# A change to a kernel

A Trainium2 kernel in raw Bass. Each change is traced through the code before it is run; then its result is given, and at the end why.

## The inputs

From the reference program:

~~~python
kernel_name = 'mk_prb_d1_jaxref_r4_85c1eb'
~~~

The reference program's inputs, by name, type and shape:

~~~text
L0_attn_x: float32 [4, 512, 512]
L0_attn_w_in: float32 [512, 2320]
L0_attn_conv_w: float32 [1280, 4]
L0_attn_conv_b: float32 [1280]
L0_attn_dt_bias: float32 [16]
L0_attn_A_log: float32 [16]
L0_attn_D: float32 [16]
L0_attn_norm_w: float32 [1024]
L0_attn_w_out: float32 [1024, 512]
L0_ffn_W1: float32 [2048, 512]
L0_ffn_W2: float32 [512, 2048]
L0_ffn_W3: float32 [2048, 512]
~~~

## The kernel

This version passes the check below. Parts that the changes do not touch are left out, as marked.

~~~python
import numpy as np
import concourse.bass as bass
from concourse import mybir
from contextlib import ExitStack
FP32, FP16, BF16, I32 = mybir.dt.float32, mybir.dt.float16, mybir.dt.bfloat16, mybir.dt.int32
ALU, ACT, AX = mybir.AluOpType, mybir.ActivationFunctionType, mybir.AxisListType
P = 128
NB, L, D = 4, 512, 512
KD = D // P
E, NH, HD, NS = 1024, 16, 64, 128
QE = E // P
CONV = E + 2 * NS
MC, MZ = CONV // P, E // P
TAPS = 4
NC = L // P
HF = 2048
JF = HF // P
EPS = 1e-5
HID = 2.0 ** -24
XS = 1024.0
NT = MC + MZ + 2 * JF
PARTS, W2R = 5, 4
AHEAD = 3
FREE_BANK = 3
DT = 2 * E + 2 * NS
B_TILE, C_TILE = QE, QE + 1
CONV_ORDER = [B_TILE, C_TILE] + list(range(QE))
G0 = 4
N_FRONT = MC + MZ
G1_PIECES = ((4, 8), (8, 12), (12, 16), (16, 18))
RING = (("1", 0), ("3", 0), ("1", 1), ("3", 1), ("1", 2), ("3", 2), ("1", 3), ("3", 3))
NRING = 5
RING_AT = {key: n for n, key in enumerate(RING)}
KC = 4
RAWS = 6
RAW_LEAD = 8
FIRST = ("B G1Q C C0 G1S C1 Z0 DT C2 KA0 Z1 KA1 C3 Z2 K0 SUM KA2 C4 Z3 K1 KA3 C5 Z4 K2 C6 Z5 K3 KS WOL C7 E0 Z6 Z7 "
         "F0 F1 F2 F3 A0").split()
SPLITS = {0: (3,), 3: (4, 5, 6)}
FRONT = "CZCCZCZCZCZCPCZCZCPZ"
FIRST_AT = ([("WOQ", q, q // 2 + 1) for q in range(8)] + [("WOS", 0, 6)] +
            [("WOH", q, at) for q, at in enumerate((7, 7, 8, 8, 9, 10, 11, 12))] +
            [("XL", 0, 15), ("HL", 0, 28), ("W2S", 0, 29)] +
            [("F", m, at) for m, at in enumerate((2, 4, 6, 8, 10, 12, 14, 16, 18, 20, 22, 24), 4)] +
            [("H", j, 30 + j) for j in range(JF)])
STEP_FIRST = {"T": (3, 8, 17, 26), "E": (None, 7, 14, 22), "X": (4, 11, 18, 29), "Y": (7, 14, 22, 32), "N": (9, 16, 24, 34), "Q": (9, 16, 24, 34),
              "V": (11, 18, 26, 36), "W": (14, 20, 28, 38)}
PREP_FIRST = {"LN": 28}
STEP_AT = {
    "T": (3, 7, 17, 26),
    "X": (3, 11, 18, 29),
    "S": (6, 12, 20, 27),
    "R": (8, 16, 24, 35),
    "E": (None, 6, 14, 22),
    "Y": (6, 14, 22, 32),
    "N": (8, 16, 24, 34),
    "Q": (8, 16, 24, 34),
    "V": (10, 18, 26, 36),
    "W": (12, 20, 28, 38),
}
PREP_AT = {"LN": 35, "XT": 40, "DT": 41, "SUM": 48}
def first_front():
    tokens = []
    for t in FIRST:
        head = t if t in ("G1S", "G1Q", "KS") or not t[-1].isdigit() else t[:-1]
        i = 0 if head == t else int(t[-1])
        tokens.append(("C", B_TILE) if t == "B" else ("C", C_TILE) if t == "C" else (head, i))
    return tokens
# ... lines 69 to 91 left out
    for at, _, item in sorted(steps):
# ... lines 93 to 96 left out
WEIGHTS, EVICTED = ("C", "Z", "A", "U"), ("C", "Z", "A", "U", "H")
SCHEDULES = [make_schedule(b) for b in range(NB)]
STREAMS = [[key for key in s if key[0] in WEIGHTS] for s in SCHEDULES]
POS = [{key: n for n, key in enumerate(s)} for s in STREAMS]
LAST = SCHEDULES[NB - 1]
assert all(s == STREAMS[1] for s in STREAMS[1:])
def make_evictions():
    order = [(b, key) for b, s in enumerate(SCHEDULES) for key in s if key[0] in EVICTED]
    return {k: n for n, k in enumerate(order)}
EVICTION = make_evictions()
def make_banks(b):
    users = [key for key in SCHEDULES[b] if key[0] in WEIGHTS + ("F",)]
    return {key: ((4 + n, None) if n < 2 else ((n - 2) % 3, users[n - 3] if n >= 5 else None))
            for n, key in enumerate(users)}
BANKS = [make_banks(b) for b in range(NB)]
def make_tanhs(b):
    stream, keys = STREAMS[b], []
    for n, key in enumerate(stream):
        keys += [key] * (key[0] in "ZA") + [stream[n - 1]] * (n > 0 and stream[n - 1][0] == "C")
    return keys
TANH_KEYS = [make_tanhs(b) for b in range(NB)]
TANH = [{key: n for n, key in enumerate(keys)} for keys in TANH_KEYS]
NTANH = len(TANH[0])
C_ORDER = {i: n for n, i in enumerate(CONV_ORDER)}
def splits_at(p):
    if p < max(SPLITS):
        return SPLITS.get(p, ())
    return SPLITS.get(p, (p + AHEAD,) if p + AHEAD < NT else ())
class Signal:
    def __init__(self, sem, per_batch, start):
        self.sem, self.per_batch, self.start = sem, per_batch, start
    def at(self, nb, i):
        assert nb * self.per_batch + self.start + i >= 0
        return nb * self.per_batch + (self.start + i + 1)
class Steps:
    def __init__(self, sem):
        self.sem, self.n = sem, 0
    def step(self, ins):
        ins.then_inc(self.sem, 1)
        self.n += 1
        return self.n
def build(nc, x, w_in, w_dt, w1, w3, w2, w_out, conv_w, conv_b, dt_bias, a_log, d_cols, norm_w, consts, out):
    w2_mid = nc.dram_tensor("w2_mid", (P, JF, D), FP32, kind="Internal").ap()
    w2_parts = nc.dram_tensor("w2_parts", (JF, P, 2 * D), FP16, kind="Internal").ap()
    w_parts = nc.dram_tensor("w_parts", (NT, P, 2 * KD * P), FP16, kind="Internal").ap()
    cs_rows = nc.dram_tensor("cs_rows", (NB, NC, NH, P), FP32, kind="Internal").ap()
    ecs_rows = nc.dram_tensor("ecs_rows", (NB, NC, NH, P), FP32, kind="Internal").ap()
    ctx = ExitStack()
    with ctx:
        def sb(name, shape, dt=FP32):
            return ctx.enter_context(nc.sbuf_tensor(name, shape, dt))
        def sem(name):
            return ctx.enter_context(nc.semaphore(name))
# ... lines 150 to 158 left out
        dtb, nega, dcol, nw = sb("dtb", [P, NH]), sb("nega", [P, NH]), sb("dcol", [P, QE]), sb("nw", [P, QE])
# ... lines 160 to 170 left out
        used = [0]
        def view(words, dt=FP32):
            a = arena[:, used[0]:used[0] + words]
            used[0] += words
            return a if dt == FP32 else a.bitcast(dt)
        def cut(v, n):
            return v.rearrange("p (a b) -> p a b", a=n)
        def at(start, words):
            return arena[:, start:start + words]
        hid_at = used[0]
        hid_hi, hid_lo = cut(view(JF * L // 2, FP16), JF), cut(view(JF * L // 2, FP16), JF)
        XT = cut(view(MC * L), MC)
        gz = cut(view(MZ * L), MZ)
        csbc_at = used[0]
        csbc, Eb = cut(view(NH * P), NH), cut(view(NH * P), NH)
        Xdt_at = used[0]
        Xdt, Xdec, ecsb, state, t1, XD, y = (view(E) for _ in range(7))
        Bs, Gm = view(P), view(P)
# ... lines 189 to 204 left out
        w2s_at = used[0]
        w2s = [cut(view(D, FP16), 2) for _ in range(W2R)]
        xraw_at = used[0]
        xraw = cut(view(NC * D), NC)
        racc_at = used[0]
        racc = cut(view(NC * D), NC)
        xr_at = used[0]
        xr = [view(D) for _ in range(2)]
        W4 = NC * NH
        dr, de, du, dl, dm, dtv, av, cs_s, dec, tot = (view(W4) for _ in range(10))
        csT, ecsT = view(L)[0:NH, :], view(L)[0:NH, :]
        st = cut(view(NC * 6), NC)
        mv = cut(view(NC * 2), NC)
        lv, lr, lt, lm = (view(NC) for _ in range(4))
        rstd, nmr, rp1, nmr_cur, rp1_cur = (view(NC) for _ in range(5))
        assert used[0] <= arena_words
        TILE = KD * P
        CHUNK = 4 * TILE
        staged = at(hid_at, 2 * G0 * TILE + 8 * TILE).rearrange("p (n c) -> p n c", c=TILE)
# ... lines 224 to 237 left out
        def front_raw(p):
            return raw[p] if p < 2 else staged[:, p - 2, :].rearrange("p (k m) -> p k m", k=KD)
        def raw_tile(p):
            return front_raw(p) if p < N_FRONT else raws[(p - N_FRONT) % RAWS]
        ps = ctx.enter_context(nc.psum_tensor("ps", [P, 8 * L], FP32))
        def bank(i, n=1):
            return ps[:, i * L:(i + n) * L]
# ... lines 245 to 257 left out
        d_xraw, d_cst, d_csbc, d_ecsb, d_out = sem("d_xraw"), sem("d_cst"), sem("d_csbc"), sem("d_ecsb"), sem("d_out")
# ... lines 259 to 270 left out
        def signal(name, per_batch, start=0):
            signals.append(Signal(sem(name), per_batch, start))
            return signals[-1]
# ... lines 274 to 289 left out
        pe_diag = signal("pe_diag", NC, 1)
        pe_tot = signal("pe_tot", NC)
        pe_mean = signal("pe_mean", NC)
        pe_wout = signal("pe_wout", NC, 1)
        gm_ok = signal("gm_ok", NC)
        xdt_ok = signal("xdt_ok", NC)
        bs_ok = signal("bs_ok", NC)
        xd_ok = signal("xd_ok", NC)
        xdec_ok = signal("xdec_ok", NC - 1)
        emin_ok = signal("emin_ok", NC, 1)
        eexp_ok = signal("eexp_ok", NC)
        m_ok = signal("m_ok", NC)
        t1_ok = signal("t1_ok", NC - 1, 1)
        t2_ok = signal("t2_ok", NC - 1)
        state0_ok = signal("state0_ok", 1)
        sdec_ok = signal("sdec_ok", NC - 2)
        state_ok = signal("state_ok", NC - 2)
        diag_read = signal("diag_read", NC, 1)
        ygate_ok = signal("ygate_ok", NC)
        sq_ok = signal("sq_ok", NC)
# ... lines 310 to 328 left out
        sums_ok = signal("sums_ok", 1)
# ... lines 330 to 332 left out
        N_PAR = 6
        def evicted(b, key):
            return evac.at(0, EVICTION[b, key])
        def weight_tile(key):
            kind, i = key
            return w1[i] if kind == "A" else w3[i]
        def group(p):
            return IN0 if p < G0 else IN1 if p < N_FRONT else W13
        def tile_bank(b, key):
            return bank(BANKS[b][key][0])
        def out_bank(c):
            return (bank(FREE_BANK), bank(FREE_BANK)) if c < NC - 1 else (bank(5), bank(5))
        block = ctx.enter_context(nc.Block())
        def load_raw(sp, p):
            q = p - N_FRONT
            if q >= RAWS:
                sp.wait_ge(w_lo.sem, w_lo.at(0, p - RAWS))
            elif q < 2:
                sp.wait_ge(w_lo.sem, w_lo.at(0, q))
            sp.dma_start(raws[q % RAWS].rearrange("p k m -> p (k m)"), weight_tile(STREAMS[0][p])).then_inc(d_raw[q % RAWS], 16)
        def load_w2_raw(sp, k):
            sp.wait_ge(w_lo.sem, w_lo.at(0, k + 3 if k % 2 == 0 else k + 10))
            sp.dma_start(w2_pair[k].rearrange("p (n d) -> p n d", n=2),
                         w2[2 * k:2 * k + 2].rearrange("n p d -> p n d")).then_inc(d_w2r[k], 16)
        def load_h(sp, j):
            if j >= W2R:
                sp.wait_ge(h_done, j - W2R + 1)
            sp.dma_start(h_raw[j % W2R], w2_mid[:, j, :]).then_inc(d_h[j % W2R], 16)
        def store_parts(sp, p):
            sp.wait_ge(w_lo.sem, w_lo.at(0, p))
            sp.dma_start(w_parts[POS[1][STREAMS[0][p]]], parts[p % PARTS]).then_inc(d_wst[p % PARTS], 16)
        def load_parts(sp, g):
            sp.wait_ge(tile_done.sem, tile_done.at(0, g - PARTS))
            if g < NT + PARTS:
                first = POS[0][STREAMS[1][g - NT]]
                sp.wait_ge(d_wst[g % PARTS], (NT // PARTS) * 16)
                sp.wait_ge(d_wst[first % PARTS], (first // PARTS + 1) * 16)
            sp.dma_start(parts[g % PARTS], w_parts[g % NT]).then_inc(d_parts[g % PARTS], 16)
        def load_w2(sp, b, j):
            sp.wait_ge(w2_used.sem, w2_used.at(b, j - W2R))
            sp.dma_start(w2s[j % W2R], w2_parts[j].rearrange("p (a d) -> p a d", a=2)).then_inc(d_w2s[j % W2R], 16)
        def load_ring(sp, n):
            what, k = RING[n]
            if n >= NRING:
                before, kb = RING[n - NRING]
                if before == "1":
                    sp.wait_ge(k_act, kb + 1)
                else:
                    sp.wait_ge(k_pool, 4 * (kb + 1))
            src = {"1": w1, "3": w3}[what]
            sp.dma_start(ring[n % NRING].rearrange("p (n c) -> p n c", n=4),
                         src[4 * k:4 * k + 4].rearrange("n p c -> p n c")).then_inc(d_ring[n % NRING], 16)
        @block.sync
        def _(sp):
# ... lines 387 to 400 left out
            for b in range(NB):
                for kind, i in SCHEDULES[b]:
# ... lines 403 to 411 left out
                        if NT <= g < NB * NT:
                            load_parts(sp, g)
                    if kind == "K":
                        for n in range(NRING + 2 * i, min(NRING + 2 * i + 2, len(RING))):
                            load_ring(sp, n)
                    elif kind == "F":
                        sp.wait_ge(f_out_ok, i + 1)
                        sp.dma_start(w2_mid[i * 8:(i + 1) * 8].rearrange("a j d -> (a j) d"), w2m[i % 2]).then_inc(d_mid[i % 2], 16)
                    elif kind == "HL":
                        sp.wait_ge(emin_ok.sem, emin_ok.at(0, NC - 1))
                        for s in range(2):
                            sp.wait_ge(d_mid[s], 16 * (JF // 2))
                        for j in range(W2R):
                            load_h(sp, j)
                    elif kind == "H":
                        if i + W2R < JF:
                            load_h(sp, i + W2R)
                        sp.wait_ge(evac.sem, evicted(0, (kind, i)))
                        sp.dma_start(w2_parts[i].rearrange("p (a d) -> p a d", a=2), w2s[i % W2R]).then_inc(d_w2st[i % W2R], 16)
# ... lines 431 to 434 left out
                    elif kind == "XL":
                        if b == 0:
                            sp.wait_ge(wo_l, QE)
                        sp.wait_ge(pe_xt.sem, pe_xt.at(b, NC - 1))
                        sp.dma_start(xraw, x[b + 1].rearrange("(t p) d -> p t d", p=P)).then_inc(d_xraw, 16)
# ... lines 440 to 451 left out
        def three(out_ap, lhs, rhs, n):
            for i in range(n):
                for s, (a, c) in enumerate(((0, 0), (0, 1), (1, 0))):
                    ins = nc.tensor.matmul(out_ap, lhs(i, a), rhs(i, c), start=(i == 0 and s == 0),
                                           stop=(i == n - 1 and s == 2))
            return ins
        def xt_bank(nb, t):
            return bank((6, 7, 5, 6)[t] if nb == 1 else 4 + t)
        def pe_transposes(pe, nb, quarters=range(NC)):
            for t in quarters:
# ... lines 462 to 469 left out
                for k in range(KD):
                    ins = nc.tensor.transpose(xt_bank(nb, t)[:, k * P:(k + 1) * P], xraw[:, t, k * P:(k + 1) * P], ident)
                ins.then_inc(pe_xt.sem, 1)
        def pe_dt_proj(pe, nb):
            if nb == 0:
                pe.wait_ge(wdt_l, 1)
            pe.wait_ge(xl_ok.sem, xl_ok.at(nb, NC - 1))
            xs, ws = (xh, xl), (wdt_hi, wdt_lo)
            for t in range(NC):
                ins = three(bank(6)[:, t * NH:(t + 1) * NH], lambda k, a: xs[a][:, k, t * P:(t + 1) * P],
                            lambda k, c: ws[c][:, k, :], KD)
            ins.then_inc(pe_dt.sem, 1)
        def pe_cumsums(pe, nb):
            pe.wait_ge(dt_a.sem, dt_a.at(nb, 0))
            nc.tensor.matmul(bank(7)[:, 0:W4], tri_le, av, start=True, stop=True)
            nc.tensor.matmul(bank(7)[:, W4:2 * W4], tri_gt, av, start=True, stop=True)
            nc.tensor.matmul(bank(7)[:, 2 * W4:3 * W4], ones, av, start=True, stop=True).then_inc(pe_sums.sem, 1)
            for t in range(NC):
                ins = nc.tensor.matmul(bank(6)[0:NH, t * P:(t + 1) * P], av[:, t * NH:(t + 1) * NH], tri_le,
                                       start=True, stop=True)
            ins.then_inc(pe_cst.sem, 1)
        def pe_norm(pe, lo, hi, done):
            nc.tensor.matmul(bank(FREE_BANK)[:, 0:hi - lo], ones, row_sq[:, lo:hi], start=True, stop=True).then_inc(done, 1)
        @block.tensor
        def _(pe):
# ... lines 495 to 501 left out
            for b in range(NB):
# ... lines 503 to 516 left out
                def project(key):
                    p = POS[b][key]
                    if b == 0:
                        pe.wait_ge(w_lo.sem, w_lo.at(0, p))
                        if p == 0:
                            pe.wait_ge(xl_ok.sem, xl_ok.at(0, NC - 1))
                    else:
                        pe.wait_ge(d_parts[p % PARTS], ((b - 1) * (NT // PARTS) + p // PARTS + 1) * 16)
                    to = claim(key)
                    w = (part_hi[p % PARTS], part_lo[p % PARTS])
                    three(to, lambda k, a: w[a][:, k, :], lambda k, c: xs[c][:, k, :], KD).then_inc(tile_done.sem, 1)
                for kind, i in SCHEDULES[b]:
# ... lines 529 to 590 left out
                    elif kind == "S":
# ... lines 592 to 602 left out
                        if c < NC - 1:
                            pe.wait_ge(xdec_ok.sem, xdec_ok.at(b, c))
                            for h in range(2):
                                ins = nc.tensor.matmul(bank(4 + h), Bs, Xdec[:, h * L:(h + 1) * L], start=True, stop=True)
                            ins.then_inc(pe_state.sem, 1)
                    elif kind == "Y":
                        pe.wait_ge(m_ok.sem, m_ok.at(b, c))
                        if c > 0:
                            pe.wait_ge(t1_ok.sem, t1_ok.at(b, c - 1))
                        for h in range(NH):
                            r, q = HD * (h % 2), h // 2
                            ins = nc.tensor.matmul(bank(6, 2)[r:r + HD, q * P:(q + 1) * P], Xdt[:, h * HD:(h + 1) * HD],
                                                   Eb[:, h, :], start=True, stop=True)
                        ins.then_inc(pe_diag.sem, 1)
                    elif kind == "N":
                        pe.wait_ge(sq_ok.sem, sq_ok.at(b, c))
# ... lines 619 to 628 left out
                    elif kind == "W":
                        if b == 0 and c == 0:
                            pe.wait_ge(wo_l, QE)
                        pe.wait_ge(yl_ok.sem, yl_ok.at(b, c))
                        pe.wait_ge(mean_read.sem, mean_read.at(b, c))
                        ys = (yh, yl)
                        three(out_bank(c)[1], lambda q, a: ys[a][:, q, :], lambda q, d: wos[d][:, q, :], QE).then_inc(pe_wout.sem, 1)
                    elif kind == "G":
                        pe.wait_ge(hid_l.sem, hid_l.at(b, i))
# ... lines 638 to 642 left out
                        for t in (0, FREE_BANK, 1, 2):
# ... lines 644 to 647 left out
                            for s, (a, d) in enumerate(((0, 0), (0, 1), (1, 0))):
                                ins = nc.tensor.matmul(bank(t), hw[a][:, i, t * P:(t + 1) * P], w2s[i % W2R][:, d, :],
                                                       start=(i == 0 and s == 0), stop=(i == JF - 1 and s == 2),
                                                       skip_group_check=True)
                        ins.then_inc(w2_used.sem, 1)
                    elif kind == "XT":
                        pe.wait_ge(diag_read.sem, diag_read.at(b, NC - 1))
# ... lines 655 to 660 left out
        def act_xn(act, nb):
            act.wait_ge(ln_ok.sem, ln_ok.at(nb, 0))
            for t in range(NC):
                nc.scalar.activation(xraw[:, t, :], xraw[:, t, :], ACT.Identity, bias=nmr[:, t:t + 1],
                                     scale=rstd[:, t:t + 1]).then_inc(xn_ok.sem, 1)
        def act_xh(act, nb, quarters=range(NC)):
            for t in quarters:
                act.wait_ge(pe_xt.sem, pe_xt.at(nb, t))
                nc.scalar.activation(xh[:, :, t * P:(t + 1) * P], xt_bank(nb, t).rearrange("p (k n) -> p k n", k=KD),
                                     ACT.Copy, scale=XS).then_inc(xh_ok.sem, 1)
        def act_dt(act, steps, nb):
            act.wait_ge(dt_raw.sem, dt_raw.at(nb, 0))
            k = steps.step(nc.scalar.activation(de, dr, ACT.Abs))
            act.wait_ge(steps.sem, k)
            nc.scalar.activation(de, de, ACT.Exp, scale=-1.0).then_inc(dt_exp.sem, 1)
            act.wait_ge(dt_u.sem, dt_u.at(nb, 0))
            nc.scalar.activation(dl, du, ACT.Ln).then_inc(dt_ln.sem, 1)
        def act_sums(act, steps, nb):
            act.wait_ge(pe_sums.sem, pe_sums.at(nb, 0))
            nc.scalar.activation(cs_s, bank(7)[:, 0:W4], ACT.Copy)
            nc.scalar.activation(dec, bank(7)[:, W4:2 * W4], ACT.Exp)
            nc.scalar.activation(tot, bank(7)[:, 2 * W4:3 * W4], ACT.Exp).then_inc(sums_ok.sem, 1)
            act.wait_ge(pe_cst.sem, pe_cst.at(nb, 0))
            if nb > 0:
                act.wait_ge(d_cst, nb * 32)
            nc.scalar.activation(csT, bank(6)[0:NH, :], ACT.Copy).then_inc(cst_ok.sem, 1)
            nc.scalar.activation(ecsT, bank(6)[0:NH, :], ACT.Exp).then_inc(ecst_ok.sem, 1)
            act.wait_ge(cst_ok.sem, cst_ok.at(nb, 0))
            act.dma_start(cs_rows[nb].rearrange("c h l -> h c l"), csT.rearrange("h (c l) -> h c l", c=NC)).then_inc(d_cst, 16)
            act.wait_ge(ecst_ok.sem, ecst_ok.at(nb, 0))
            act.dma_start(ecs_rows[nb].rearrange("c h l -> h c l"), ecsT.rearrange("h (c l) -> h c l", c=NC)).then_inc(d_cst, 16)
        @block.scalar
        def _(act):
# ... lines 694 to 699 left out
            def square(junk, w, column, done):
                nc.scalar.activation(junk, w, ACT.Square, accum_out=row_sq[:, column:column + 1]).then_inc(done, 1)
# ... lines 702 to 712 left out
            nc.scalar.activation(xraw[:, NC - 1, :], xraw[:, NC - 1, :], ACT.Identity, bias=nmr[:, NC - 1:NC],
                                 scale=rstd[:, NC - 1:NC]).then_inc(xn_act, 1)
            def split_hi(p):
                if p < N_FRONT:
                    act.wait_ge(scale_g0 if p < G0 else scale_g1, 1)
                else:
                    act.wait_ge(d_raw[(p - N_FRONT) % RAWS], ((p - N_FRONT) // RAWS + 1) * 16)
                    act.wait_ge(scale_13, 1)
                act.wait_ge(tile_done.sem, tile_done.at(0, p - PARTS))
                if p >= PARTS:
                    act.wait_ge(d_wst[p % PARTS], (p // PARTS) * 16)
                n = group(p)
                nc.scalar.activation(part_hi[p % PARTS], raw_tile(p), ACT.Copy, scale=scl[:, n:n + 1]).then_inc(w_hi.sem, 1)
            act_xh(act, 0, (0, 1))
            split_hi(0)
            act_xh(act, 0, (2, 3))
            for p in range(1, AHEAD):
                split_hi(p)
            nc.scalar.activation(wdt_hi[:], wdt_raw, ACT.Copy, scale=scl[:, IN0:IN0 + 1]).then_inc(wdt_h, 1)
            act.wait_ge(d_par, 16 * N_PAR)
            nc.scalar.activation(nega[:], nega[:], ACT.Exp).then_inc(alog_e, 1)
            for k in range(2):
                act.wait_ge(d_g1[k], 16)
                act.wait_ge(sq_g0 if k == 0 else sq_g1, 3 if k == 0 else k)
                square(sq_act[0], staged[:, G1_PIECES[k][0] - 2:G1_PIECES[k][1] - 2, :].rearrange("p n c -> p (n c)"), SQ_G1 + k, sq_g1)
            for b in range(NB):
                def tanh_slot(key):
                    n = TANH[b][key]
                    if n < 2:
                        if b > 0:
                            act.wait_ge(evac.sem, evicted(b - 1, STREAMS[b - 1][NT - 1]))
                        return tb[n % 2]
                    kind, i = TANH_KEYS[b][n - 2]
                    if kind == "C":
                        act.wait_ge(xt_done.sem, xt_done.at(b, C_ORDER[i]))
                    else:
                        act.wait_ge(evac.sem, evicted(b, (kind, i)))
                    return tb[n % 2]
                def finish(key):
# ... lines 752 to 764 left out
                    elif kind in "ZA":
                        slot = tanh_slot(key)
                        act.wait_ge(tile_done.sem, tile_done.at(b, p))
                        nc.scalar.activation(slot, src, ACT.Tanh, scale=(f_half if kind == "Z" else f_13)[:, 0:1]).then_inc(tanh_ok.sem, 1)
                    else:
                        if i == 0:
                            act.wait_ge(w2_used.sem, w2_used.at(b, -1))
                        act.wait_ge(evac.sem, evicted(b, key))
                        nc.scalar.activation(hid_hi[:, i, :], hs[i % 2], ACT.Copy).then_inc(hid_h.sem, 1)
                    if p > 0 and STREAMS[b][p - 1][0] == "C":
                        last = STREAMS[b][p - 1]
# ... lines 776 to 778 left out
                for kind, i in SCHEDULES[b]:
# ... lines 780 to 800 left out
                    elif kind == "F":
# ... lines 802 to 809 left out
                        act.wait_ge(f_done, i + 1)
                        nc.scalar.activation(w2m[i % 2], tile_bank(0, (kind, i)), ACT.Copy).then_inc(f_out_ok, 1)
                    elif kind == "H":
                        act.wait_ge(h_done, i + 1)
# ... lines 814 to 816 left out
                        else:
                            act.wait_ge(w2_used.sem, w2_used.at(0, i - W2R))
                            act.wait_ge(d_w2st[i % W2R], 16 * (i // W2R))
                        nc.scalar.activation(w2s[i % W2R][:, 0, :], bank(4), ACT.Copy, scale=f_had[:, 0:1]).then_inc(had_hi, 1)
                    elif kind == "WOQ":
                        act.wait_ge(d_wo, 16)
# ... lines 823 to 826 left out
                    elif kind == "WOH":
                        act.wait_ge(scale_wo, 1)
                        nc.scalar.activation(wo_hi[:, i, :], wo_raw[:, i, :], ACT.Copy, scale=nws[:, i:i + 1]).then_inc(wo_h, 1)
                    elif kind == "E":
                        if b == 0 and c == 0:
                            act.wait_ge(k_pool, 4 * KC)
                            act.wait_ge(k_act, KC)
                        elif b == 1 and c == 0:
                            act.wait_ge(h_done, JF)
                        act.wait_ge(d_cst, (b + 1) * 32)
                        act.wait_ge(emin_ok.sem, emin_ok.at(b, c - 1))
                        act.dma_start(csbc.rearrange("p h l -> p (h l)"),
                                      cs_rows[b, c].rearrange("h l -> (h l)").partition_broadcast(P)).then_inc(d_csbc, 16)
                        if c > 0:
                            act.wait_ge(t1_ok.sem, t1_ok.at(b, c - 2))
                            for r in range(2):
                                act.dma_start(ecsb[HD * r:HD * r + HD, :].rearrange("p (q l) -> p q l", q=QE),
                                              ecs_rows[b, c].rearrange("(q r) l -> r q l", r=2)[r].partition_broadcast(HD)).then_inc(d_ecsb, 16)
                    elif kind == "T":
                        if b == 0 and c == 0:
                            act.wait_ge(k_sums, KC)
                        act.wait_ge(mamba_evac.sem, mamba_evac.at(b, max(c - 2, -1)))
                        act.dma_start(xr[c % 2], x[b, c * P:(c + 1) * P, :]).then_inc(d_xr[c % 2], 16)
                        act.wait_ge(pe_b.sem, pe_b.at(b, c))
                        nc.scalar.activation(Bs, bank(6)[:, 0:P], ACT.Copy).then_inc(bs_ok.sem, 1)
                    elif kind == "X":
                        act.wait_ge(emin_ok.sem, emin_ok.at(b, c))
                        nc.scalar.activation(Eb, Eb, ACT.Exp).then_inc(eexp_ok.sem, 1)
                    elif kind == "S":
                        if c == 0:
                            act.wait_ge(pe_state.sem, pe_state.at(b, 0))
                            nc.scalar.activation(state, bank(4, 2), ACT.Copy).then_inc(state0_ok.sem, 1)
                    elif kind == "Y":
                        act.wait_ge(ygate_ok.sem, ygate_ok.at(b, c))
                        nc.scalar.activation(t1, y, ACT.Square, accum_out=ssum).then_inc(sq_ok.sem, 1)
                    elif kind == "N":
                        act.wait_ge(yscl_ok.sem, yscl_ok.at(b, c))
                        act.wait_ge(pe_wout.sem, pe_wout.at(b, c - 1))
                        nc.scalar.activation(yh, y.rearrange("p (q l) -> p q l", q=QE), ACT.Copy, scale=yscl).then_inc(yh_ok.sem, 1)
                    elif kind == "LN":
                        act_xn(act, i)
# ... lines 868 to 904 left out
        def dve_xl(dve, nb, quarters=range(NC)):
            for t in quarters:
                dve.wait_ge(xh_ok.sem, xh_ok.at(nb, t))
                nc.vector.scalar_tensor_tensor(out=xl[:, :, t * P:(t + 1) * P], in0=xt_bank(nb, t).rearrange("p (k n) -> p k n", k=KD),
                                               scalar=XS, in1=xh[:, :, t * P:(t + 1) * P], op0=ALU.mult,
                                               op1=ALU.subtract).then_inc(xl_ok.sem, 1)
        def heads(v):
            return v.rearrange("p (c h) -> p c h", c=NC)
        def dve_dt(dve, steps, nb):
# ... lines 914 to 917 left out
            dve.wait_ge(dt_exp.sem, dt_exp.at(nb, 0))
            nc.vector.tensor_scalar(du, de, 1.0, None, ALU.add).then_inc(dt_u.sem, 1)
            dve.wait_ge(dt_u.sem, dt_u.at(nb, 0))
            k = steps.step(nc.vector.scalar_tensor_tensor(out=de, in0=du, scalar=-1.0, in1=de, op0=ALU.add, op1=ALU.subtract))
# ... lines 922 to 933 left out
        def _(dve):
            steps = Steps(dve_steps)
            nc.vector.memset(row_sq[:], 2.0 ** -60).then_inc(guards, 1)
            def to_scale(n, sums, op):
                v, h = total[:, n:n + 1], half[:, n:n + 1]
                k = steps.step(nc.vector.tensor_reduce(out=v, in_=sums, axis=AX.X, op=op))
                dve.wait_ge(steps.sem, k)
                k = steps.step(nc.vector.tensor_scalar(h.bitcast(I32), v.bitcast(I32), 1, 0x3F800000, ALU.logical_shift_right,
                                                       ALU.bitwise_and))
                dve.wait_ge(steps.sem, k)
                steps.step(nc.vector.tensor_scalar(scl[:, n:n + 1].bitcast(I32), h.bitcast(I32), -1, 204 << 23, ALU.mult, ALU.add))
                k = steps.step(nc.vector.tensor_scalar(inv[:, n:n + 1].bitcast(I32), h.bitcast(I32), 1, 50 << 23, ALU.mult, ALU.add))
                dve.wait_ge(steps.sem, k)
# ... lines 947 to 954 left out
            def split_lo(p):
                dve.wait_ge(w_hi.sem, w_hi.at(0, p))
                n = group(p)
                nc.vector.scalar_tensor_tensor(out=part_lo[p % PARTS], in0=raw_tile(p), scalar=scl[:, n:n + 1],
                                               in1=part_hi[p % PARTS], op0=ALU.mult, op1=ALU.subtract).then_inc(w_lo.sem, 1)
# ... lines 960 to 981 left out
            for b in range(NB):
                def silu_conv(key):
                    n = TANH[b][key]
                    dve.wait_ge(tanh_ok.sem, tanh_ok.at(b, n))
                    nc.vector.scalar_tensor_tensor(out=XT[:, key[1], :], in0=tb[n % 2], scalar=1.0,
                                                   in1=acc[C_ORDER[key[1]] % 2], op0=ALU.add,
                                                   op1=ALU.mult).then_inc(xt_done.sem, 1)
# ... lines 989 to 1027 left out
                for kind, i in SCHEDULES[b]:
# ... lines 1029 to 1064 left out
                    elif kind == "H":
                        dve.wait_ge(had_hi, i + 1)
                        nc.vector.scalar_tensor_tensor(out=w2s[i % W2R][:, 1, :], in0=bank(4), scalar=f_had[:, 0:1],
                                                       in1=w2s[i % W2R][:, 0, :], op0=ALU.mult, op1=ALU.subtract).then_inc(evac.sem, 1)
                    elif kind == "WOS":
                        dve.wait_ge(sum_wo, 1)
                        to_scale(WO, bank(FREE_BANK)[:, 0:9], ALU.add)
                        steps.step(nc.vector.tensor_copy(f_out[:], inv[:, WO:WO + 1]))
                        nc.vector.tensor_scalar(nws[:], nw[:], scl[:, WO:WO + 1], None, ALU.mult).then_inc(scale_wo, 1)
                    elif kind == "WOH":
                        dve.wait_ge(wo_h, i + 1)
                        nc.vector.scalar_tensor_tensor(out=wo_lo[:, i, :], in0=wo_raw[:, i, :], scalar=nws[:, i:i + 1],
                                                       in1=wo_hi[:, i, :], op0=ALU.mult, op1=ALU.subtract).then_inc(wo_l, 1)
                    elif kind == "T":
                        dve.wait_ge(pe_x.sem, pe_x.at(b, c))
                        nc.vector.tensor_tensor(Xdt.rearrange("p (h d) -> p h d", h=NH),
                                                bank(4, 2).rearrange("p (h d) -> p h d", h=NH),
                                                dtv[:, c * NH:(c + 1) * NH].unsqueeze(2).to_broadcast([P, NH, HD]),
                                                ALU.mult).then_inc(xdt_ok.sem, 1)
                        dve.wait_ge(pe_g.sem, pe_g.at(b, c))
                        nc.vector.tensor_tensor(Gm, bank(7)[:, 0:P], tri_le, ALU.mult).then_inc(gm_ok.sem, 1)
                    elif kind == "X":
                        dve.wait_ge(eexp_ok.sem, eexp_ok.at(b, c))
                        dve.wait_ge(gm_ok.sem, gm_ok.at(b, c))
                        nc.vector.tensor_tensor(Eb, Eb, Gm.unsqueeze(1).to_broadcast([P, NH, P]), ALU.mult).then_inc(m_ok.sem, 1)
                    elif kind == "S":
                        if c > 0:
                            dve.wait_ge(pe_off.sem, pe_off.at(b, c - 1))
                            dve.wait_ge(d_ecsb, (b * (NC - 1) + c) * 32)
                            nc.vector.tensor_tensor(t1, bank(6, 2), ecsb, ALU.mult).then_inc(t1_ok.sem, 1)
                    elif kind == "R":
                        if 0 < c < NC - 1:
                            dve.wait_ge(pe_state.sem, pe_state.at(b, c))
                            dve.wait_ge(sdec_ok.sem, sdec_ok.at(b, c - 1))
                            nc.vector.tensor_tensor(state, bank(4, 2), state, ALU.add).then_inc(state_ok.sem, 1)
                    elif kind == "Y":
                        dve.wait_ge(pe_diag.sem, pe_diag.at(b, c))
                        if c > 0:
                            dve.wait_ge(t2_ok.sem, t2_ok.at(b, c - 1))
                        else:
                            dve.wait_ge(xd_ok.sem, xd_ok.at(b, c))
                        nc.vector.tensor_tensor(y, bank(6, 2), XD, ALU.add).then_inc(diag_read.sem, 1)
                        dve.wait_ge(diag_read.sem, diag_read.at(b, c))
                        y3 = y.rearrange("p (q l) -> p q l", q=QE)
# ... lines 1109 to 1124 left out
                    elif kind == "V":
                        y3 = y.rearrange("p (q l) -> p q l", q=QE)
                        dve.wait_ge(yh_ok.sem, yh_ok.at(b, c))
                        nc.vector.scalar_tensor_tensor(out=yl, in0=y3, scalar=yscl, in1=yh, op0=ALU.mult,
                                                       op1=ALU.subtract).then_inc(yl_ok.sem, 1)
                        dve.wait_ge(pe_mean.sem, pe_mean.at(b, c))
                        nc.vector.tensor_scalar(nv, out_bank(c)[0][:, 1:2], EPS, None, ALU.add).then_inc(mean_read.sem, 1)
                        dve.wait_ge(mean_read.sem, mean_read.at(b, c))
                        rsqrt(dve, steps, nv, nr, ntmp, yhalf)
# ... lines 1134 to 1158 left out
        def _(pool):
            for b in range(NB):
                for kind, i in SCHEDULES[b]:
                    c = i
                    if kind == "U":
                        pool.wait_ge(hid_h.sem, hid_h.at(b, i))
                        nc.gpsimd.tensor_tensor(hid_lo[:, i, :], hs[i % 2], hid_hi[:, i, :], ALU.subtract).then_inc(hid_l.sem, 1)
                    elif kind == "KA":
                        n = RING_AT["3", i]
                        pool.wait_ge(d_ring[n % NRING], 16 * (n // NRING + 1))
                        if i >= 2:
                            pool.wait_ge(k_sums, i - 1)
                        for s in range(4):
                            piece = slice(s * TILE, (s + 1) * TILE)
                            nc.gpsimd.tensor_tensor(sq_pool[i % 2][:, piece], ring[n % NRING][:, piece], ring[n % NRING][:, piece],
                                                    ALU.mult).then_inc(k_pool, 1)
                    elif kind == "E":
                        pool.wait_ge(d_csbc, (b * NC + (c + 1)) * 16)
                        pool.wait_ge(sums_ok.sem, sums_ok.at(b, 0))
                        pool.wait_ge(pe_diag.sem, pe_diag.at(b, c - 1))
                        for h in range(NH):
                            ins = nc.gpsimd.tensor_scalar(Eb[:, h, :], csbc[:, h, :], cs_s[:, c * NH + h:c * NH + h + 1], 0.0,
                                                          ALU.subtract, ALU.min)
                        ins.then_inc(emin_ok.sem, 1)
                    elif kind == "T":
                        pool.wait_ge(xt_done.sem, xt_done.at(b, MC - 1))
                        pool.wait_ge(diag_read.sem, diag_read.at(b, c - 1))
                        for q in range(QE):
                            ins = nc.gpsimd.tensor_scalar(XD[:, q * P:(q + 1) * P], XT[:, q, c * P:(c + 1) * P], dcol[:, q:q + 1],
                                                          None, ALU.mult)
                        ins.then_inc(xd_ok.sem, 1)
                        if c < NC - 1:
                            pool.wait_ge(xdt_ok.sem, xdt_ok.at(b, c))
                            nc.gpsimd.tensor_tensor(Xdec.rearrange("p (h d) -> p h d", h=NH), Xdt.rearrange("p (h d) -> p h d", h=NH),
                                                    dec[:, c * NH:(c + 1) * NH].unsqueeze(2).to_broadcast([P, NH, HD]),
                                                    ALU.mult).then_inc(xdec_ok.sem, 1)
                    elif kind == "S" and c > 0:
                        pool.wait_ge(t1_ok.sem, t1_ok.at(b, c - 1))
                        pool.wait_ge(xd_ok.sem, xd_ok.at(b, c))
                        nc.gpsimd.tensor_tensor(XD, XD, t1, ALU.add).then_inc(t2_ok.sem, 1)
                        if c < NC - 1:
                            nc.gpsimd.tensor_tensor(state.rearrange("p (h d) -> p h d", h=NH), state.rearrange("p (h d) -> p h d", h=NH),
                                                    tot[:, c * NH:(c + 1) * NH].unsqueeze(2).to_broadcast([P, NH, HD]),
                                                    ALU.mult).then_inc(sdec_ok.sem, 1)
def constants():
    k = np.arange(P)
    signs = 1.0 - 2.0 * (np.array([[bin(a & c).count("1") for c in k] for a in k]) % 2)
    sixteen = np.kron(signs[:16, :16], np.eye(8))
    return np.concatenate([np.eye(P), k[:, None] <= k[None, :], k[:, None] > k[None, :],
                           np.ones((P, P)), signs, sixteen], axis=1).astype(np.float32)
def kernel(L0_attn_x, L0_attn_w_in, L0_attn_conv_w, L0_attn_conv_b, L0_attn_dt_bias, L0_attn_A_log, L0_attn_D,
# ... lines 1210 to 1214 left out
    def tiled(w, columns):
        return np.stack([w[:, col:col + P].reshape(KD, P, P).transpose(1, 0, 2).reshape(P, KD * P) for col in columns])
# ... lines 1217 to 1219 left out
    def shuffled(w):
        return w.reshape(JF, 8, 16, D).transpose(0, 2, 1, 3).reshape(HF, D).T
# ... lines 1222 to 1238 left out
    args = [nc.dram_tensor(n, a.shape, mybir.dt.from_np(a.dtype), kind="ExternalInput").ap() for n, a in arrays.items()]
    out = nc.dram_tensor("out", (NB, L, D), FP32, kind="ExternalOutput").ap()
# ... lines 1241 to 1244 left out
~~~

## The check

Each version is built for the chip and then run in the instruction-level simulator with its race detector on. The run must end, and the outputs must be finite and agree with the reference within bounds. A version can fail by a data race, a semaphore race, a deadlock, NaN or inf, wrong values, a read of memory that it has not written, or a refusal by the build. The simulator fills memory that was never written with NaN and refuses most reads of bytes that still belong to an earlier tile.

## Change 1, to the kernel above

~~~diff
--- before.py
+++ after.py
@@ -43,12 +43,13 @@
             [("XL", 0, 15), ("HL", 0, 28), ("W2S", 0, 29)] +
             [("F", m, at) for m, at in enumerate((2, 4, 6, 8, 10, 12, 14, 16, 18, 20, 22, 24), 4)] +
             [("H", j, 30 + j) for j in range(JF)])
-STEP_FIRST = {"T": (3, 8, 17, 26), "E": (None, 7, 14, 22), "X": (4, 11, 18, 29), "Y": (7, 14, 22, 32), "N": (9, 16, 24, 34), "Q": (9, 16, 24, 34),
+STEP_FIRST = {"T": (3, 8, 17, 26), "E": (None, 7, 14, 22), "X": (4, 11, 18, 29), "XB": (5, 12, 19, 30), "Y": (7, 14, 22, 32), "N": (9, 16, 24, 34), "Q": (9, 16, 24, 34),
               "V": (11, 18, 26, 36), "W": (14, 20, 28, 38)}
 PREP_FIRST = {"LN": 28}
 STEP_AT = {
     "T": (3, 7, 17, 26),
     "X": (3, 11, 18, 29),
+    "XB": (4, 12, 19, 30),
     "S": (6, 12, 20, 27),
     "R": (8, 16, 24, 35),
     "E": (None, 6, 14, 22),
@@ -211,7 +212,7 @@
         xr_at = used[0]
         xr = [view(D) for _ in range(2)]
         W4 = NC * NH
-        dr, de, du, dl, dm, dtv, av, cs_s, dec, tot = (view(W4) for _ in range(10))
+        dr, de, du, dl, dm, dtv, av, cs_neg, dec, tot = (view(W4) for _ in range(10))
         csT, ecsT = view(L)[0:NH, :], view(L)[0:NH, :]
         st = cut(view(NC * 6), NC)
         mv = cut(view(NC * 2), NC)
@@ -296,8 +297,7 @@
         bs_ok = signal("bs_ok", NC)
         xd_ok = signal("xd_ok", NC)
         xdec_ok = signal("xdec_ok", NC - 1)
-        emin_ok = signal("emin_ok", NC, 1)
-        eexp_ok = signal("eexp_ok", NC)
+        eexp_ok = signal("eexp_ok", NC * NH, NH)
         m_ok = signal("m_ok", NC)
         t1_ok = signal("t1_ok", NC - 1, 1)
         t2_ok = signal("t2_ok", NC - 1)
@@ -418,7 +418,7 @@
                         sp.wait_ge(f_out_ok, i + 1)
                         sp.dma_start(w2_mid[i * 8:(i + 1) * 8].rearrange("a j d -> (a j) d"), w2m[i % 2]).then_inc(d_mid[i % 2], 16)
                     elif kind == "HL":
-                        sp.wait_ge(emin_ok.sem, emin_ok.at(0, NC - 1))
+                        sp.wait_ge(eexp_ok.sem, eexp_ok.at(0, NC * NH - 1))
                         for s in range(2):
                             sp.wait_ge(d_mid[s], 16 * (JF // 2))
                         for j in range(W2R):
@@ -677,7 +677,7 @@
             nc.scalar.activation(dl, du, ACT.Ln).then_inc(dt_ln.sem, 1)
         def act_sums(act, steps, nb):
             act.wait_ge(pe_sums.sem, pe_sums.at(nb, 0))
-            nc.scalar.activation(cs_s, bank(7)[:, 0:W4], ACT.Copy)
+            nc.scalar.activation(cs_neg, bank(7)[:, 0:W4], ACT.Copy, scale=-1.0)
             nc.scalar.activation(dec, bank(7)[:, W4:2 * W4], ACT.Exp)
             nc.scalar.activation(tot, bank(7)[:, 2 * W4:3 * W4], ACT.Exp).then_inc(sums_ok.sem, 1)
             act.wait_ge(pe_cst.sem, pe_cst.at(nb, 0))
@@ -834,7 +834,7 @@
                         elif b == 1 and c == 0:
                             act.wait_ge(h_done, JF)
                         act.wait_ge(d_cst, (b + 1) * 32)
-                        act.wait_ge(emin_ok.sem, emin_ok.at(b, c - 1))
+                        act.wait_ge(eexp_ok.sem, eexp_ok.at(b, c * NH - 1))
                         act.dma_start(csbc.rearrange("p h l -> p (h l)"),
                                       cs_rows[b, c].rearrange("h l -> (h l)").partition_broadcast(P)).then_inc(d_csbc, 16)
                         if c > 0:
@@ -849,9 +849,15 @@
                         act.dma_start(xr[c % 2], x[b, c * P:(c + 1) * P, :]).then_inc(d_xr[c % 2], 16)
                         act.wait_ge(pe_b.sem, pe_b.at(b, c))
                         nc.scalar.activation(Bs, bank(6)[:, 0:P], ACT.Copy).then_inc(bs_ok.sem, 1)
-                    elif kind == "X":
-                        act.wait_ge(emin_ok.sem, emin_ok.at(b, c))
-                        nc.scalar.activation(Eb, Eb, ACT.Exp).then_inc(eexp_ok.sem, 1)
+                    elif kind in ("X", "XB"):
+                        if kind == "X":
+                            act.wait_ge(d_csbc, (b * NC + (c + 1)) * 16)
+                            act.wait_ge(sums_ok.sem, sums_ok.at(b, 0))
+                            act.wait_ge(pe_diag.sem, pe_diag.at(b, c - 1))
+                        first_head = 0 if kind == "X" else NH // 2
+                        for h in range(first_head, first_head + NH // 2):
+                            nc.scalar.activation(Eb[:, h, :], csbc[:, h, :], ACT.Exp,
+                                                 bias=cs_neg[:, c * NH + h:c * NH + h + 1]).then_inc(eexp_ok.sem, 1)
                     elif kind == "S":
                         if c == 0:
                             act.wait_ge(pe_state.sem, pe_state.at(b, 0))
@@ -1083,10 +1089,11 @@
                                                 ALU.mult).then_inc(xdt_ok.sem, 1)
                         dve.wait_ge(pe_g.sem, pe_g.at(b, c))
                         nc.vector.tensor_tensor(Gm, bank(7)[:, 0:P], tri_le, ALU.mult).then_inc(gm_ok.sem, 1)
-                    elif kind == "X":
-                        dve.wait_ge(eexp_ok.sem, eexp_ok.at(b, c))
+                    elif kind == "XB":
+                        dve.wait_ge(eexp_ok.sem, eexp_ok.at(b, (c + 1) * NH - 1))
                         dve.wait_ge(gm_ok.sem, gm_ok.at(b, c))
-                        nc.vector.tensor_tensor(Eb, Eb, Gm.unsqueeze(1).to_broadcast([P, NH, P]), ALU.mult).then_inc(m_ok.sem, 1)
+                        nc.vector.scalar_tensor_tensor(out=Eb, in0=Eb, scalar=1.0, in1=Gm.unsqueeze(1).to_broadcast([P, NH, P]), op0=ALU.min,
+                                                       op1=ALU.mult).then_inc(m_ok.sem, 1)
                     elif kind == "S":
                         if c > 0:
                             dve.wait_ge(pe_off.sem, pe_off.at(b, c - 1))
@@ -1172,21 +1179,11 @@
                             piece = slice(s * TILE, (s + 1) * TILE)
                             nc.gpsimd.tensor_tensor(sq_pool[i % 2][:, piece], ring[n % NRING][:, piece], ring[n % NRING][:, piece],
                                                     ALU.mult).then_inc(k_pool, 1)
-                    elif kind == "E":
-                        pool.wait_ge(d_csbc, (b * NC + (c + 1)) * 16)
-                        pool.wait_ge(sums_ok.sem, sums_ok.at(b, 0))
-                        pool.wait_ge(pe_diag.sem, pe_diag.at(b, c - 1))
-                        for h in range(NH):
-                            ins = nc.gpsimd.tensor_scalar(Eb[:, h, :], csbc[:, h, :], cs_s[:, c * NH + h:c * NH + h + 1], 0.0,
-                                                          ALU.subtract, ALU.min)
-                        ins.then_inc(emin_ok.sem, 1)
                     elif kind == "T":
                         pool.wait_ge(xt_done.sem, xt_done.at(b, MC - 1))
                         pool.wait_ge(diag_read.sem, diag_read.at(b, c - 1))
-                        for q in range(QE):
-                            ins = nc.gpsimd.tensor_scalar(XD[:, q * P:(q + 1) * P], XT[:, q, c * P:(c + 1) * P], dcol[:, q:q + 1],
-                                                          None, ALU.mult)
-                        ins.then_inc(xd_ok.sem, 1)
+                        nc.gpsimd.tensor_tensor(XD.rearrange("p (q l) -> p q l", q=QE), XT[:, 0:QE, c * P:(c + 1) * P],
+                                                dcol[:].unsqueeze(2).to_broadcast([P, QE, P]), ALU.mult).then_inc(xd_ok.sem, 1)
                         if c < NC - 1:
                             pool.wait_ge(xdt_ok.sem, xdt_ok.at(b, c))
                             nc.gpsimd.tensor_tensor(Xdec.rearrange("p (h d) -> p h d", h=NH), Xdt.rearrange("p (h d) -> p h d", h=NH),
~~~

### Trace

1. The diff in order.
   - The tables gain "XB" at (5, 12, 19, 30) in batch 0 and (4, 12, 19, 30) afterwards.
   - `cs_s` becomes `cs_neg`, one of the ten W4 views.
   - `emin_ok` goes, and `eexp_ok` becomes `signal("eexp_ok", NC * NH, NH)`.
   - The sync "HL" wait moves to `eexp_ok`.
   - `act_sums` writes the negated copy from bank 7.
   - The "E" guard on `csbc` moves to `eexp_ok`.
   - ScalarE X/XB does 8 + 8 head activations from `csbc` into `Eb`.
   - VectorE moves from "X" to "XB", with a min by 1 and then the product with `Gm`.
   - Pool loses "E", and its eight `XD` instructions become one broadcast product.

2. Names. `cs_neg` is written in `act_sums` and read only in X/XB. No printed line still uses `cs_s` or `emin_ok`. The view count is unchanged, so no space is added.

3. Semaphore arithmetic. `at` gives 64·nb + 16 + i + 1.
   - "E" for b=0, c=0 uses i=-1 and waits for 16, the start offset. For c=1, i=15 gives 32, which is 16 plus the first 16 heads. For b=1, c=0 the value is 80 = 16 + 64.
   - VectorE "XB" for c=0 waits for 32. For b=3, c=3 it waits for 192+16+64 = 272, exactly the total.
   - "HL" waits for at(0, 63) = 80, the last head of batch 0.
   
   The code that supplies start offsets is left out. `tile_done.at(0, p - PARTS)` already needs an offset of at least 5, since `at` asserts a nonnegative index, so offsets above 1 are in use. Only ScalarE issues the per-head increments.

4. Does the broadcast DMA overwrite `csbc` under a reader? "E"(1) sits at 7 or 6, after "XB"(0) at 5 or 4. "E"(2) at 14 follows "XB"(1) at 12, and "E"(3) at 22 follows "XB"(2) at 19. Each wait covers all 16 heads, and its increments come from earlier ScalarE instructions. The DMA wait therefore holds the overwrite without blocking itself.

5. Does X read finished bytes and write free ones? It waits `d_csbc` for (4b+c+1)·16, `sums_ok`, and `pe_diag.at(b, c - 1)`. The `cs_neg` write is two instructions before the `sums_ok` increment on ScalarE, whose queue the Trainium skill's PSUM page calls strict FIFO. `pe_diag` ends the reads of `Eb` by the previous Y, which itself followed `m_ok`. XB uses the same waits by queue position and touches heads 8 to 15. VectorE then waits for all heads, so no half-finished `Eb` is multiplied.

6. What did Pool lose with its "E" waits? T(0) reads `dec` with no direct `sums_ok` wait left. It does wait `xt_done.at(b, MC - 1)`. In batch 0, "SUM" stands before C7 in FIRST; the C7 tanh is a later ScalarE instruction, VectorE waits on its `tanh_ok`, and only then comes `xt_done`. Later batches run "SUM" in the previous batch. So `dec` and `tot` are ordered by that chain.

7. Pool's `pe_diag` wait also protected `Xdec` from overwrite under the state matmul. For c=1, T waits `diag_read.at(b, 0)`; VectorE raises that after `pe_diag`(0), and PE issued S(0)'s matmuls before Y(0)'s, MATMULs completing in order. The old `Xdec` is finished with. `XD` is covered by the same `diag_read`, since that instruction reads it.

8. Arena reuse at c=0, b=0. `ring` and the square buffers may alias `Eb` or `XD`; those views are left out. X(0) follows the `d_csbc` DMA, which followed `k_pool` ≥ 16 and `k_act` ≥ 4. ScalarE T(0) also waits `k_sums`, at position 3, before X(0) at 4. Pool's T(0) follows C7's `xt_done`, and C7 stands after K3 and KS in FIRST. Nothing printed is left unordered.

9. Operands. The bias is a [128,1] fp32 pointer in SBUF, which ACTIVATE takes. The new `XD` product is [128, 8, 128] on all three sides, with `dcol` broadcast over l and no PSUM operand on Pool. VectorE's two SBUF tensors both start at partition 0, so the quadrant hazard is absent.

10. Numbers. The old form was exp(min(d, 0)); the new one is min(exp(d), 1). They agree, exp being monotone and 1 at 0. For l < s, d is positive and may exceed 88, giving +inf in `Eb`. Would inf times the zero in `Gm` be NaN? `op0=ALU.min` with 1.0 comes first, so the factor is 1 and the product 0. Entries with l ≥ s have d ≤ 0. A passing inf could exist on the way, depending on input values not shown; no later consumer sees it, as PE waits for `m_ok`.

11. Cycles. PE Y(c) needs VectorE XB(c): 5 before 7, 12 before 14, 19 before 22, 30 before 32. At 12, XB(1) ties with S(1) in steady batches. S waits `pe_off`(0) and `ecsb`, neither of which needs `m_ok`(1), so either order works.

12. "HL" deserves more care. Before, it waited for Pool's E(3) at 22. Now it needs ScalarE's XB(3) at 30. H(0) is also at 30, and ScalarE's H(0) waits `h_done` ≥ 1, which plausibly rests on the `h_raw` loads behind "HL". With XB(3) first on ScalarE, the loads go out and H(0) proceeds. With H(0) first, ScalarE would wait for loads gated by its own later instructions. The tie is broken by the middle field in `sorted(steps)`, filled in the left-out part of make_schedule, so this cannot be settled from printed lines. The tables give XB(3) no position strictly after H(0).

13. Does "HL" at 28 stall sync work that ScalarE needs to reach 30? Raw loads run up to 8 tiles ahead by RAW_LEAD. `split_hi(49)` needs the store of tile 44, an earlier tile than those near 28. The exact placement of stores is left out; nothing printed makes a cycle.

14. Weighing. No printed line shows a certain fault. The remaining risks are the tie at 30, a deadlock in one ordering, and a possible inf in `Eb` before the min. The riskiest new access is Pool's unguarded read of `dec`, closed by `pool.wait_ge(xt_done.sem, xt_done.at(b, MC - 1))` through the C7 tanh. The forecast is a pass.

Verdict before the run: it passes the check (chance of passing: 68 in 100).

### Result

The version produced NaN or inf.

~~~text
NonfiniteError: dt.float32@arena_set+17536:[[45669, 128], [1, 128]]_acted has 4211 nonfinite elements, 25.701904296875%
~~~

## Trying a fix

Step 10 names this inf but dismisses it. Offset 17536 is `csbc` head 1; 4211 of its 128·128 Exp results overflow (25.70 percent), and the check refuses them before `ALU.min`. The bound must precede Exp: VectorE forms max(-`csbc`, `cs_neg`) per chunk, serving both halves and leaving Pool unloaded.

~~~diff
--- before.py
+++ after.py
@@ -298,4 +298,5 @@
         xd_ok = signal("xd_ok", NC)
         xdec_ok = signal("xdec_ok", NC - 1)
+        cmin_ok = signal("cmin_ok", NC)
         eexp_ok = signal("eexp_ok", NC * NH, NH)
         m_ok = signal("m_ok", NC)
@@ -852,10 +853,10 @@
                     elif kind in ("X", "XB"):
                         if kind == "X":
-                            act.wait_ge(d_csbc, (b * NC + (c + 1)) * 16)
+                            act.wait_ge(cmin_ok.sem, cmin_ok.at(b, c))
                             act.wait_ge(sums_ok.sem, sums_ok.at(b, 0))
                             act.wait_ge(pe_diag.sem, pe_diag.at(b, c - 1))
                         first_head = 0 if kind == "X" else NH // 2
                         for h in range(first_head, first_head + NH // 2):
-                            nc.scalar.activation(Eb[:, h, :], csbc[:, h, :], ACT.Exp,
+                            nc.scalar.activation(Eb[:, h, :], csbc[:, h, :], ACT.Exp, scale=-1.0,
                                                  bias=cs_neg[:, c * NH + h:c * NH + h + 1]).then_inc(eexp_ok.sem, 1)
                     elif kind == "S":
@@ -1090,4 +1091,10 @@
                         dve.wait_ge(pe_g.sem, pe_g.at(b, c))
                         nc.vector.tensor_tensor(Gm, bank(7)[:, 0:P], tri_le, ALU.mult).then_inc(gm_ok.sem, 1)
+                    elif kind == "X":
+                        dve.wait_ge(d_csbc, (b * NC + (c + 1)) * 16)
+                        dve.wait_ge(sums_ok.sem, sums_ok.at(b, 0))
+                        nc.vector.scalar_tensor_tensor(out=csbc, in0=csbc, scalar=-1.0,
+                                                       in1=cs_neg[:, c * NH:(c + 1) * NH].unsqueeze(2).to_broadcast([P, NH, P]),
+                                                       op0=ALU.mult, op1=ALU.max).then_inc(cmin_ok.sem, 1)
                     elif kind == "XB":
                         dve.wait_ge(eexp_ok.sem, eexp_ok.at(b, (c + 1) * NH - 1))
~~~

Exp now receives min(`csbc`, cs) - cs, never above 0, so no head overflows, and unmasked entries keep their value. `cmin_ok` takes the place of the removed `emin_ok`, and the reload of `csbc` still waits for every Exp. New waits follow "E" in the schedule. The main remaining risk is the tie of "XB" with H(0) at 30, which the overflow may have hidden as a deadlock. A pass is likelier than not. Chance of passing: 77 in 100.

The patched version deadlocked.

~~~text
DeadlockException: Deadlock detected!
simulate(): machine quiescent with 13 timeline(s) still parked — deadlock:
  Core 0: ACT waits for PE, PE waits for SP, SP waits for ACT.
  Core 0: ACT is stuck at I-6881 (EventSemaphore, just before kernel.py:821): h_done (Sem193) is 0 and must be >= 1. PE I-1931 (Matmult, kernel.py:570) would add 1, but PE is stuck at it; 15 more instructions would add to it.
  Core 0: PE is stuck at I-1931 (Matmult, kernel.py:570): d_h0 (Sem130) is 0 and must be >= 16. SP I-296 (DMACopy, kernel.py:361) would add 16, but comes 1 instruction after I-295, where SP is stuck; 3 more instructions would add to it.
[cut]
~~~

### A second try, on top of the first

The overflow is gone, and the deadlock that it hid shows; step 12 named it. ScalarE waits at H(0) for `h_done` (Sem193), TensorE for `d_h0` (Sem130), and SP at I-295, just ahead of the `load_h` copy I-296. That is likely the "HL" wait for `eexp_ok.at(0, NC * NH - 1)`, whose last increments come from XB(3). Both XB(3) and H(0) stand at 30, and ScalarE takes H(0) first. The change set this off by putting the last heads at 30, behind the point that "HL" at 28 must feed. The wait itself must stay, since it covers the last reads of `csbc`. XB(3) therefore needs a place before 30, with X(3) before it: 28 and 29 in `STEP_FIRST`. Later batches have no "HL". The message is cut after these three engines.

~~~diff
--- before.py
+++ after.py
@@ -44,5 +44,5 @@
             [("F", m, at) for m, at in enumerate((2, 4, 6, 8, 10, 12, 14, 16, 18, 20, 22, 24), 4)] +
             [("H", j, 30 + j) for j in range(JF)])
-STEP_FIRST = {"T": (3, 8, 17, 26), "E": (None, 7, 14, 22), "X": (4, 11, 18, 29), "XB": (5, 12, 19, 30), "Y": (7, 14, 22, 32), "N": (9, 16, 24, 34), "Q": (9, 16, 24, 34),
+STEP_FIRST = {"T": (3, 8, 17, 26), "E": (None, 7, 14, 22), "X": (4, 11, 18, 28), "XB": (5, 12, 19, 29), "Y": (7, 14, 22, 32), "N": (9, 16, 24, 34), "Q": (9, 16, 24, 34),
               "V": (11, 18, 26, 36), "W": (14, 20, 28, 38)}
 PREP_FIRST = {"LN": 28}
~~~

XB(3) now precedes H(0) whatever the tie order, so ScalarE raises the last of the 80 counts before it waits for `h_done`, and SP can issue the loads. E(3) at 22, Y(2) at 22 and T(3) at 26 still precede X(3). ScalarE reached H(0) with SP parked, so items up to 29 likely need nothing from behind "HL". New ties with "LN" and "W2S", and faults in later batches, are the remaining risks. Chance of passing: 85 in 100.

The patched version passed the check.

The pass bears out both cures: the bound ahead of Exp, and XB(3) at 29 instead of the tie at 30; it was not run on a chip. The change's per-head Exp and freed Pool "E" stay, at the price of one more VectorE pass over `csbc` before both halves. "The wait itself must stay" is a guess: what "HL" loads over is left out, and no run tried without it. The message on SP is cut; that I-295 is the "HL" wait rests on the printed code ahead of `load_h` and on the pass.

## Why change 1 failed

The check lists NaN or inf as a failure of its own, and the message shows that it is applied to an activation's result, not only to the outputs. Before the change, Pool's `ALU.subtract, ALU.min` with 0.0 stood ahead of `ACT.Exp` and kept every argument at or below 0.

The second rule is that engines which wait in a circle never go on. A wait is safe only if its increments come from instructions that need nothing from behind it. The old "HL" wait rested on Pool's E(3) at 22, ahead of "HL" at 28; the change moved it onto the last ScalarE heads, which came after H(0) in that engine's own order.

On a chip (not run), harm from the inf is unlikely if VectorE's min of inf and 1 gives 1, since `Gm` holds 0 there. The ScalarE page has exp return +Inf for +Inf and overflow far positive. The circle of waits is another matter: waits that cannot be met would hang a chip too.

The trace in hindsight. Step 10 reached the first fault and dropped it: "A passing inf could exist on the way, depending on input values not shown; no later consumer sees it". It assumed that only consumed values count, though the check does not limit "NaN or inf" to the outputs. The clamp ahead of `ACT.Exp` in the kernel before the change showed that positive differences were expected.

Step 12 described the second fault and rightly left the tie open, since its order is set in left-out code. The run after the first try showed the bad order. A wait that moves from 22 to a tie at 30 should have weighed more in the forecast.

Step 14 listed both faults as remaining risks, yet forecast a pass and ranked the `dec` read as the riskiest access. The patched version passes with that read under the same chain.

Step 7 takes S(0) to be issued before Y(0) on PE. In `STEP_AT` both stand at 6, a tie that the printed lines do not break, so for later batches that argument is open; the patched version shows no fault there.

Step 13 calls tile 44 "an earlier tile than those near 28". That compares a tile number with a schedule position whose unit is left out, so it closes nothing.

To carry over. When a change moves a clamp from before an exp to after it, bound the exp's argument over masked entries too: under a check of intermediate results, a later min or a zero mask does not excuse an overflow. When it moves a wait onto a later signal, make sure that the instruction which raises that signal does not stand in its engine's queue behind one that the wait must feed; a tie in a table settles this only once its tie-break is read.
